# First full version of the four-layer edge-conditioned GNN kernel: slot windows over sorted edges, edge MLP, gather, scatter by one-hot matmuls, root update and layer norm

A Trainium2 kernel in raw Bass, reviewed for correctness before it was run.

## The reference

~~~python
import numpy as np
import jax
import jax.numpy as jnp
def _softmax(x, axis=-1):
    return jax.nn.softmax(x, axis=axis)
def _gelu(x):
    return jax.nn.gelu(x, approximate=True)
def _silu(x):
    return jax.nn.silu(x)
def _sigmoid(x):
    return jax.nn.sigmoid(x)
def _layernorm(x, axis=-1, eps=1e-05):
    m = jnp.mean(x, axis=axis, keepdims=True)
    v = jnp.var(x, axis=axis, keepdims=True)
    return (x - m) / jnp.sqrt(v + eps)
def _scatter_add(tgt, idx, src, axis=0):
    return tgt.at[idx].add(src)
def _segment_sum(src, seg, n):
    return jax.ops.segment_sum(src, seg, n)
kernel_name = 'mk_gnn_resnorm_d1_gnn_r32_dfb0d1'
def setup_inputs(seed: int=0):
    np.random.seed(seed)
    _w = jnp.asarray
    def _rec_inputs():
        import jax
        import jax.numpy as jnp
        _gk = jax.random.key(seed)
        x = 0.0001712 + 1 * jax.random.normal(jax.random.fold_in(_gk, 1), (3125, 16), jnp.float32)
        src = jax.random.randint(jax.random.fold_in(_gk, 2), (100000,), 0, 3125, jnp.int32)
        dst = jax.random.randint(jax.random.fold_in(_gk, 3), (100000,), 0, 3125, jnp.int32)
        _o = jnp.argsort(dst, stable=True)
        src = src[_o]
        dst = dst[_o]
        edge_attr_6 = jax.random.uniform(jax.random.fold_in(_gk, 11), (100000, 6), jnp.float32, 0.0, 1)
        return (x, src, dst, edge_attr_6)
    x, src, dst, edge_attr_6 = _rec_inputs()
    def _L0_gnn_setup():
        import jax, jax.numpy as jnp
        import numpy as np
        LATENT = 16
        KDIM = 128
        EDIM = 6
        DEPTH = 4
        N_NODES = 50000
        N_EDGES = 25000
        def _kernel_net(edge_attr, kW1, kb1, kW2, kb2, kW3, kb3):
            h = jax.nn.gelu(edge_attr @ kW1 + kb1)
            h = jax.nn.gelu(h @ kW2 + kb2)
            return h @ kW3 + kb3
        key = jax.random.key(seed)
        ks = jax.random.split(key, 12)
        inp = {'nodes': jax.random.normal(ks[0], (N_NODES, LATENT), dtype=jnp.float32), 'edge_index': jax.random.randint(ks[1], (2, N_EDGES), 0, N_NODES, dtype=jnp.int64), 'edge_attr': jax.random.uniform(ks[2], (N_EDGES, EDIM), dtype=jnp.float32), 'kW1': jax.random.normal(ks[3], (EDIM, KDIM), dtype=jnp.float32) / np.sqrt(EDIM), 'kb1': jnp.zeros((KDIM,), dtype=jnp.float32), 'kW2': jax.random.normal(ks[4], (KDIM, KDIM), dtype=jnp.float32) / np.sqrt(KDIM), 'kb2': jnp.zeros((KDIM,), dtype=jnp.float32), 'kW3': jax.random.normal(ks[5], (KDIM, LATENT * LATENT), dtype=jnp.float32) / np.sqrt(KDIM), 'kb3': jnp.zeros((LATENT * LATENT,), dtype=jnp.float32), 'root_W': jax.random.normal(ks[6], (DEPTH, LATENT, LATENT), dtype=jnp.float32) / np.sqrt(LATENT), 'root_b': jnp.zeros((DEPTH, LATENT), dtype=jnp.float32)}
        return inp
    _L0_gnn_all = _L0_gnn_setup()
    _L0_gnn_in = {k: v for k, v in _L0_gnn_all.items() if k in ('kW1', 'kb1', 'kW2', 'kb2', 'kW3', 'kb3', 'root_W', 'root_b')}
    del _L0_gnn_all
    return {'x': x, 'src': src, 'dst': dst, 'edge_attr_6': edge_attr_6, 'L0_gnn_kW1': _L0_gnn_in['kW1'], 'L0_gnn_kb1': _L0_gnn_in['kb1'], 'L0_gnn_kW2': _L0_gnn_in['kW2'], 'L0_gnn_kb2': _L0_gnn_in['kb2'], 'L0_gnn_kW3': _L0_gnn_in['kW3'], 'L0_gnn_kb3': _L0_gnn_in['kb3'], 'L0_gnn_root_W': _L0_gnn_in['root_W'], 'L0_gnn_root_b': _L0_gnn_in['root_b']}
def reference(x, src, dst, edge_attr_6, L0_gnn_kW1, L0_gnn_kb1, L0_gnn_kW2, L0_gnn_kb2, L0_gnn_kW3, L0_gnn_kb3, L0_gnn_root_W, L0_gnn_root_b):
    import jax
    import jax.numpy as jnp
    def _L0_gnn_ref(nodes, edge_attr, kW1, kb1, kW2, kb2, kW3, kb3, root_W, root_b, edge_index):
        import jax, jax.numpy as jnp
        import numpy as np
        LATENT = 16
        KDIM = 128
        EDIM = 6
        DEPTH = 4
        N_NODES = 50000
        N_EDGES = 25000
        def _kernel_net(edge_attr, kW1, kb1, kW2, kb2, kW3, kb3):
            h = jax.nn.gelu(edge_attr @ kW1 + kb1)
            h = jax.nn.gelu(h @ kW2 + kb2)
            return h @ kW3 + kb3
        src, dst = (edge_index[0], edge_index[1])
        n = nodes.shape[0]
        w = _kernel_net(edge_attr, kW1, kb1, kW2, kb2, kW3, kb3).reshape(-1, LATENT, LATENT)
        deg = jax.ops.segment_sum(jnp.ones((src.shape[0],), nodes.dtype), dst, num_segments=n)
        inv_deg = jnp.where(deg > 0, 1.0 / jnp.maximum(deg, 1.0), 0.0)[:, None]
        for i in range(DEPTH):
            msg = jnp.einsum('ei,eio->eo', nodes[src], w)
            agg = jax.ops.segment_sum(msg, dst, num_segments=n)
            agg = agg * inv_deg
            nodes = jax.nn.gelu(agg + nodes @ root_W[i] + root_b[i])
        return nodes
    edge_index = jnp.stack([src, dst])
    x = _layernorm(x + _L0_gnn_ref(x, edge_attr_6, L0_gnn_kW1, L0_gnn_kb1, L0_gnn_kW2, L0_gnn_kb2, L0_gnn_kW3, L0_gnn_kb3, L0_gnn_root_W, L0_gnn_root_b, edge_index), axis=-1)
    return x
_drawn_inputs = setup_inputs
def setup_inputs(seed=0):
    import zlib
    import numpy as np
    out = dict(_drawn_inputs(seed))
    spreads = {'L0_gnn_kb1': (0.0, 0.443),
     'L0_gnn_kb2': (0.0, 0.1),
     'L0_gnn_kb3': (0.0, 0.1),
     'L0_gnn_root_b': (0.0, 0.1)}
    factors = {'edge_attr_6': 3.866}
    for name, (base, spread) in spreads.items():
        noise = np.random.default_rng([zlib.crc32(name.encode()), seed]).standard_normal(out[name].shape)
        drawn = base * np.exp(spread * noise) if base else spread * noise
        out[name] = jnp.asarray(drawn.astype(out[name].dtype))
    for name, factor in factors.items():
        out[name] = (out[name] * factor).astype(out[name].dtype)
    return out
~~~

## The kernel

A first version; none has passed the check yet.

The kernel packs the destination-sorted edges into tiles of 128. Each tile is reduced into eight consecutive node slots, so the per-edge 16×16 weights are never formed: `h2` is contracted with slot-masked source features, and `w3` is applied afterwards per slot. Slot sums and degrees are spread to nodes by exact bf16 one-hot matmuls that accumulate in a PSUM bank for the whole pass. The edge MLP runs once and its output is kept in DRAM for the later layers. Engines are pipelined over 49 groups with hand-placed semaphores, and a fallback loop covers tiles wider than eight nodes.

~~~python
import concourse.bass as bass
from concourse import mybir
from contextlib import ExitStack
F32 = mybir.dt.float32
BF16 = mybir.dt.bfloat16
I32 = mybir.dt.int32
U32 = mybir.dt.uint32
ALU = mybir.AluOpType
ACT = mybir.ActivationFunctionType
AX = mybir.AxisListType
P = 128
TG = 16
SL = 8
NOWHERE = 1.0e6
EPS = 1e-5
def layout(n_nodes, n_edges, lat):
    lo = -(-n_nodes // P)
    hi = n_nodes // lo
    assert hi * lo == n_nodes and (lat + 1) * lo <= 512
    tiles = -(-n_edges // (P * TG)) * TG
    return dict(LO=lo, HI=hi, NT=tiles, NG=tiles // TG, RB=-(-tiles // P))
def constants(n_nodes, n_edges, lat):
    d = layout(n_nodes, n_edges, lat)
    at, cols = 0, {}
    for name, n in (("ident", P), ("slot_tile", TG), ("slot", 1), ("slots", SL),
                    ("first_of_hi", d["HI"]), ("his", d["HI"]), ("los", d["LO"])):
        cols[name] = (at, at + n)
        at += n
    return cols, at
def at_least(eng, sem, value):
    if not isinstance(value, int) or value > 0:
        eng.wait_ge(sem, value)
def gnn_kernel(nc, x, src, dst, edge_attr, kW1, kb1, kW2, kb2, kW3, kb3, root_W, root_b, consts, out):
    N, LAT = x.shape
    E, ED = edge_attr.shape
    K = kW2.shape[0]
    DEPTH = root_W.shape[0]
    d = layout(N, E, LAT)
    LO, HI, NT, NG, RB = d["LO"], d["HI"], d["NT"], d["NG"], d["RB"]
    cols, ncols = constants(N, E, LAT)
    NW = -(-N // SL)
    FULL, REST = E // P, E % P
    NL = LO * LAT
    NLD = NL + LO
    PER = TG * LAT
    CB = 8 * LAT
    NCB = -(-NL // CB)
    PAIRS = (NG - 3) // 2
    assert NG % 2 == 1 and NG >= 5 and K == P and TG * SL == P
    nodes_dram = nc.dram_tensor("nodes_scratch", (N, LAT), F32).ap()
    h2_dram = nc.dram_tensor("h2_scratch", (NG * P, TG * K), F32).ap()
    ctx = ExitStack()
    with ctx:
        def sb(name, shape, dt=F32):
            return ctx.enter_context(nc.sbuf_tensor(name, shape, dt))
        def sem(name):
            return ctx.enter_context(nc.semaphore(name))
        cst = sb("cst", [P, ncols])
        ident = cst[:, cols["ident"][0]:cols["ident"][1]]
        slot_tile = cst[:, cols["slot_tile"][0]:cols["slot_tile"][1]]
        slot = cst[:, cols["slot"][0]:cols["slot"][1]]
        slots = cst[:, cols["slots"][0]:cols["slots"][1]]
        first_of_hi = cst[:, cols["first_of_hi"][0]:cols["first_of_hi"][1]]
        his = cst[:, cols["his"][0]:cols["his"][1]]
        los = cst[:, cols["los"][0]:cols["los"][1]]
        ones = sb("ones", [P, P])
        w1 = sb("w1", [P, K])
        w2 = sb("w2", [K, K])
        w3 = sb("w3", [K, LAT * LAT])
        b3 = sb("b3", [LAT, LAT])
        b1 = sb("b1", [K, 1])
        b2 = sb("b2", [K, 1])
        root = sb("root", [P, DEPTH, P])
        rb = sb("rb", [P, DEPTH, LAT])
        rows_i = sb("rows_i", [P, 2, RB, P], I32)
        rows_f = sb("rows_f", [P, 2, RB, P])
        real = sb("real", [P, RB, P])
        least = sb("least", [P, RB])
        most = sb("most", [P, RB])
        wide = sb("wide", [P, RB])
        wide_any = sb("wide_any", [P, 1])
        flag = sb("flag", [P, 1], I32)
        diag = sb("diag", [P, RB, P])
        src_e = sb("src_e", [P, NT], U32)
        dst_e = sb("dst_e", [P, NT])
        base = sb("base", [P, NT])
        rel = sb("rel", [P, NT])
        picked = sb("picked", [P, NG, TG])
        node = sb("node", [P, NG])
        below = sb("below", [P, NG, HI])
        node_hi = sb("node_hi", [P, NG])
        node_lo = sb("node_lo", [P, NG])
        attr = [sb(f"attr{b}", [P, TG, 32]) for b in range(2)]
        attrT = sb("attrT", [P, 4 * P])
        h1 = [sb(f"h1_{b}", [K, 4 * P]) for b in range(2)]
        h2T = [sb(f"h2T_{b}", [K, 4 * P]) for b in range(2)]
        h2 = [sb(f"h2_{b}", [P, TG, K]) for b in range(2)]
        ix = [sb(f"ix{b}", [P, TG], U32) for b in range(2)]
        xe = [sb(f"xe{b}", [P, TG, LAT]) for b in range(2)]
        in_slot = [sb(f"in_slot{b}", [P, TG, SL]) for b in range(2)]
        xs = [sb(f"xs{b}", [P, TG, SL, LAT]) for b in range(2)]
        g_sb = [sb(f"g_sb{b}", [K, TG, SL, LAT]) for b in range(2)]
        xsum = sb("xsum", [LAT, P])
        part = [sb(f"part{s}", [P, LAT + 1], BF16) for s in range(3)]
        left = [sb(f"left{s}", [P, LAT]) for s in range(2)]
        hot_hi = [sb(f"hot_hi{b}", [P, HI], BF16) for b in range(2)]
        hot_lo = sb("hot_lo", [P, LO], BF16)
        spread = [sb(f"spread{b}", [P, 3, NLD], BF16) for b in range(2)]
        x0 = sb("x0", [P, LO, LAT])
        xn = sb("xn", [P, LO, LAT])
        agg = sb("agg", [P, NLD])
        inv = sb("inv", [P, LO])
        xT = sb("xT", [P, NCB, HI])
        root_l = sb("root_l", [P, P])
        rb_l = sb("rb_l", [P, LAT])
        pre = sb("pre", [P, LO, LAT])
        mean = sb("mean", [P, LO])
        var = sb("var", [P, LO])
        sq = sb("sq", [P, LO, LAT])
        bank = [ctx.enter_context(nc.psum_tensor(f"bank{i}", [P, 512], F32)) for i in range(8)]
        ps_g = bank[0:2]
        ps_agg = bank[2]
        ps_slot = bank[3][:, 0:LAT]
        ps_deg = bank[3][:, LAT:LAT + 1]
        ps_xsum = bank[3][0:LAT, P:2 * P]
        ps_attr, ps_1, ps_2, ps_t = bank[4:8]
        s_chain = sem("s_chain")
        s_load = sem("s_load")
        s_fill = sem("s_fill")
        s_rows = sem("s_rows")
        s_mm = sem("s_mm")
        s_copied = sem("s_copied")
        first_sem = [sem("attr_loaded0"), sem("attr_loaded1")]
        attr_loaded = first_sem
        attr_turned = sem("attr_turned")
        attrT_ready = sem("attrT_ready")
        mm1_done = sem("mm1_done")
        h1_ready = sem("h1_ready")
        mm2_done = sem("mm2_done")
        h2T_ready = sem("h2T_ready")
        h2_turned = sem("h2_turned")
        h2_ready = sem("h2_ready")
        h2_stored = [sem("h2_stored0"), sem("h2_stored1")]
        h2_loaded = [sem("h2_loaded0"), sem("h2_loaded1")]
        ix_ready = sem("ix_ready")
        gathered = [sem("gathered0"), sem("gathered1")]
        in_slot_ready = sem("in_slot_ready")
        xs_ready = sem("xs_ready")
        g_done = sem("g_done")
        g_copied = sem("g_copied")
        xsum_done = sem("xsum_done")
        xsum_copied = sem("xsum_copied")
        slot_done = sem("slot_done")
        hot_ready = sem("hot_ready")
        split_step = sem("split_step")
        slot_read = sem("slot_read")
        spread_ready = sem("spread_ready")
        scattered = sem("scattered")
        agg_ready = sem("agg_ready")
        every = [s_chain, s_load, s_fill, s_rows, s_mm, s_copied, *attr_loaded, attr_turned, attrT_ready,
                 mm1_done, h1_ready, mm2_done, h2T_ready, h2_turned, h2_ready, *h2_stored, *h2_loaded,
                 ix_ready, *gathered, in_slot_ready, xs_ready, g_done, g_copied, xsum_done, xsum_copied,
                 slot_done, hot_ready, split_step, slot_read, spread_ready, scattered, agg_ready]
        def clear_counts():
            with nc.Block() as block:
                @block.gpsimd
                def _(pool):
                    for s in every:
                        pool.sem_clear(s)
        def setup():
            block = ctx2.enter_context(nc.Block())
            @block.sync
            def _(sp):
                sp.dma_start(cst[:, :], consts).then_inc(s_load, 16)
                sp.dma_start(w2[:, :], kW2).then_inc(s_load, 16)
                sp.dma_start(w3[:, :], kW3).then_inc(s_load, 16)
                sp.dma_start(b3[:, :], kb3.rearrange("(i o) -> i o", i=LAT)).then_inc(s_load, 16)
                sp.dma_start(b1[:, :], kb1.rearrange("(k a) -> k a", a=1)).then_inc(s_load, 16)
                sp.dma_start(b2[:, :], kb2.rearrange("(k a) -> k a", a=1)).then_inc(s_load, 16)
                for j in range(4):
                    sp.dma_start(w1[32 * j:32 * j + ED, :], kW1).then_inc(s_load, 16)
                x_rows = x.rearrange("(h l) f -> h (l f)", l=LO)
                sp.dma_start(x0[0:HI, :, :].rearrange("p l f -> p (l f)"), x_rows).then_inc(s_load, 16)
                sp.dma_start(xn[0:HI, :, :].rearrange("p l f -> p (l f)"), x_rows).then_inc(s_load, 16)
                sp.dma_start(rb[:, :, :], root_b.rearrange("(a l) o -> a l o", a=1)
                             .to_broadcast([P, DEPTH, LAT])).then_inc(s_load, 16)
                sp.wait_ge(s_fill, 1)
                for q in range(8):
                    sp.dma_start(root[LAT * q:LAT * (q + 1), :, LAT * q:LAT * (q + 1)],
                                 root_W.rearrange("l i o -> i l o")).then_inc(s_load, 16)
                sp.wait_ge(s_fill, 3)
                for w, a in enumerate((src, dst)):
                    whole = FULL // P
                    if whole:
                        sp.dma_start(rows_i[:, w, 0:whole, :],
                                     a[0:whole * P * P].rearrange("(g r e) -> r g e", r=P, e=P)).then_inc(s_rows, 16)
                    more = FULL - whole * P
                    if more:
                        sp.dma_start(rows_i[0:more, w, whole, :],
                                     a[whole * P * P:FULL * P].rearrange("(r e) -> r e", e=P)).then_inc(s_rows, 16)
                    if REST:
                        sp.dma_start(rows_i[more:more + 1, w, whole, 0:REST],
                                     a[FULL * P:E].rearrange("(r e) -> r e", r=1)).then_inc(s_rows, 16)
                sp.wait_ge(s_load, 16 * 21)
            n_rows = 16 * 2 * (bool(FULL // P) + bool(FULL % P) + bool(REST))
            @block.gpsimd
            def _(pool):
                pool.memset(root[:, :, :], 0.0).then_inc(s_fill, 1)
                pool.memset(rows_i[:, 0, :, :], 0).then_inc(s_fill, 1)
                pool.memset(rows_i[:, 1, :, :], int(NOWHERE)).then_inc(s_fill, 1)
                pool.memset(ones[:, :], 1.0).then_inc(s_fill, 1)
                for b in range(2):
                    pool.memset(attr[b][:, :, :], 0.0)
                pool.memset(agg[:, :], 0.0)
            @block.vector
            def _(dve):
                done = [0]
                def link(ins):
                    done[0] += 1
                    ins.then_inc(s_chain, 1)
                    dve.wait_ge(s_chain, done[0])
                dve.wait_ge(s_load, 16 * 21)
                dve.wait_ge(s_rows, n_rows)
                link(nc.vector.tensor_copy(rows_f[:, :, :, :], rows_i[:, :, :, :]))
                link(nc.vector.tensor_reduce(least[:, :], rows_f[:, 1, :, :], AX.X, ALU.min))
                link(nc.vector.scalar_tensor_tensor(real[:, :, :], rows_f[:, 1, :, :], NOWHERE / 2,
                                                    rows_f[:, 1, :, :], ALU.is_lt, ALU.mult))
                link(nc.vector.tensor_reduce(most[:, :], real[:, :, :], AX.X, ALU.max))
                link(nc.vector.tensor_tensor(wide[:, :], most[:, :], least[:, :], ALU.subtract))
                link(nc.vector.tensor_scalar(wide[:, :], wide[:, :], float(SL - 1), None, ALU.is_gt))
                link(nc.vector.tensor_reduce(wide_any[:, :], wide[:, :], AX.X, ALU.add))
                for r in range(RB):
                    link(nc.vector.tensor_scalar(diag[:, r, :], ident, least[:, r:r + 1], None, ALU.mult))
                for r in range(RB):
                    n = min(P, NT - r * P)
                    at = slice(r * P, r * P + n)
                    dve.wait_ge(s_mm, r + 1)
                    nc.vector.tensor_copy(base[:, at], bank[r % 2][:, 0:n])
                    nc.vector.tensor_copy(src_e[:, at], bank[r % 2][:, P:P + n])
                    nc.vector.tensor_copy(dst_e[:, at], bank[r % 2][:, 2 * P:2 * P + n]).then_inc(s_copied, 1)
                dve.wait_ge(s_mm, RB + 1)
                nc.vector.tensor_copy(flag[:, :], bank[2][:, 0:1]).then_inc(s_copied, 1)
            @block.tensor
            def _(pe):
                pe.wait_ge(s_fill, 4)
                pe.wait_ge(s_chain, 7 + RB)
                for r in range(RB):
                    if r >= 2:
                        pe.wait_ge(s_copied, r - 1)
                    nc.tensor.matmul(bank[r % 2][:, 0:P], ones[:, :], diag[:, r, :], start=True, stop=True)
                    nc.tensor.transpose(bank[r % 2][:, P:2 * P], rows_f[:, 0, r, :], ident)
                    nc.tensor.transpose(bank[r % 2][:, 2 * P:3 * P], rows_f[:, 1, r, :], ident).then_inc(s_mm, 1)
                nc.tensor.matmul(bank[2][:, 0:1], ones[:, :], wide_any[:, :], start=True, stop=True).then_inc(s_mm, 1)
        def windows(new_base):
            with nc.Block() as block:
                @block.vector
                def _(dve):
                    done = [0]
                    def link(ins):
                        done[0] += 1
                        ins.then_inc(s_chain, 1)
                        dve.wait_ge(s_chain, done[0])
                    if new_base == "zero":
                        link(nc.vector.memset(base[:, :], 0.0))
                    if new_base == "next":
                        link(nc.vector.tensor_scalar(base[:, :], base[:, :], float(SL), None, ALU.add))
                    link(nc.vector.tensor_tensor(rel[:, :], dst_e[:, :], base[:, :], ALU.subtract))
                    link(nc.vector.tensor_tensor(picked[:, :, :], base[:, :].rearrange("p (g t) -> p g t", t=TG),
                                                 slot_tile.unsqueeze(1).to_broadcast([P, NG, TG]), ALU.mult))
                    link(nc.vector.tensor_reduce(node[:, :], picked[:, :, :], AX.X, ALU.add))
                    link(nc.vector.tensor_scalar(node[:, :], node[:, :], slot, None, ALU.add))
                    link(nc.vector.tensor_tensor(below[:, :, :], node[:, :].unsqueeze(2).to_broadcast([P, NG, HI]),
                                                 first_of_hi.unsqueeze(1).to_broadcast([P, NG, HI]), ALU.is_ge))
                    link(nc.vector.tensor_reduce(node_hi[:, :], below[:, :, :], AX.X, ALU.add))
                    link(nc.vector.tensor_scalar(node_hi[:, :], node_hi[:, :], -1.0, None, ALU.add))
                    link(nc.vector.scalar_tensor_tensor(node_lo[:, :], node_hi[:, :], -float(LO), node[:, :],
                                                        ALU.mult, ALU.add))
            clear_counts()
        def edge_pass(table, with_mlp):
            block_ctx = nc.Block()
            block = block_ctx.__enter__()
            def over_groups(eng, step):
                step(0, 0, 0)
                step(1, 1, 0)
                with eng.Fori(1, 1 + PAIRS) as h:
                    step(h * 2, 0, h)
                    step(h * 2 + 1, 1, h)
                step(NG - 1, 0, (NG - 1) // 2)
            @block.sync
            def _(sp):
                def store(g, b):
                    sp.wait_ge(h2_ready, 4 * (g + 1))
                    sp.dma_start(h2_dram[bass.ds(g * P, P), :], h2[b][:, :, :].rearrange("p t k -> p (t k)"))\
                      .then_inc(h2_stored[b], 16)
                def step(g, b, half):
                    if not with_mlp:
                        at_least(sp, g_done, 4 * (g - 1))
                        sp.dma_start(h2[b][:, :, :].rearrange("p t k -> p (t k)"),
                                     h2_dram[bass.ds(g * P, P), :]).then_inc(h2_loaded[b], 16)
                        return
                    at_least(sp, attr_turned, g - 1)
                    if isinstance(g, int) and g == NG - 1:
                        t = FULL - g * TG
                        if t:
                            sp.dma_start(attr[b][:, 0:t, 0:ED], edge_attr[g * TG * P:FULL * P, :]
                                         .rearrange("(t e) f -> e t f", e=P)).then_inc(attr_loaded[b], 16)
                        if REST:
                            sp.dma_start(attr[b][0:REST, t, 0:ED], edge_attr[FULL * P:E, :]).then_inc(attr_loaded[b], 16)
                    else:
                        sp.dma_start(attr[b][:, :, 0:ED], edge_attr[bass.ds(g * (TG * P), TG * P), :]
                                     .rearrange("(t e) f -> e t f", e=P)).then_inc(attr_loaded[b], 16)
                    if not isinstance(g, int) or g >= 1:
                        store(g - 1, 1 - b)
                over_groups(sp, step)
                if with_mlp:
                    store(NG - 1, 0)
                    sp.wait_ge(h2_stored[0], 16 * (NG - NG // 2))
                    sp.wait_ge(h2_stored[1], 16 * (NG // 2))
            last_loads = 16 * (bool(FULL - (NG - 1) * TG) + bool(REST))
            @block.gpsimd
            def _(pool):
                def step(g, b, half):
                    at_least(pool, gathered[b], half * (16 * TG))
                    nc.gpsimd.tensor_copy(ix[b][:, :], src_e[:, bass.ds(g * TG, TG)]).then_inc(ix_ready, 1)
                    pool.wait_ge(ix_ready, g + 1)
                    at_least(pool, xs_ready, g - 1)
                    at_least(pool, xsum_done, g - 1)
                    for t in range(TG):
                        pool.indirect_dma_start(out=xe[b][:, t, :], out_offset=None, in_=table,
                                                in_offset=bass.IndirectOffsetOnAxis(ap=ix[b][:, t:t + 1], axis=0))\
                            .then_inc(gathered[b], 16)
                over_groups(pool, step)
            @block.scalar
            def _(act):
                def step(g, b, half):
                    if with_mlp:
                        for n in range(5):
                            if n < 4:
                                i = g * 4 + n
                                act.wait_ge(mm1_done, i + 1)
                                at_least(act, mm2_done, i - 1)
                                nc.scalar.activation(h1[n % 2][:, :], ps_1[:, :], ACT.Gelu_apprx_tanh,
                                                     bias=b1[:, :]).then_inc(h1_ready, 1)
                            if n > 0:
                                i, m = g * 4 + (n - 1), n - 1
                                act.wait_ge(mm2_done, i + 1)
                                at_least(act, h2_turned, i - 1)
                                nc.scalar.activation(h2T[m % 2][:, :], ps_2[:, :], ACT.Gelu_apprx_tanh,
                                                     bias=b2[:, :]).then_inc(h2T_ready, 1)
                    at_least(act, slot_done, g - 1)
                    for j in range(4):
                        act.wait_ge(g_done, g * 4 + (j + 1))
                        nc.scalar.copy(g_sb[b][:, 4 * j:4 * j + 4, :, :].rearrange("k t s i -> k (t s i)"),
                                       ps_g[j % 2][:, :]).then_inc(g_copied, 1)
                    act.wait_ge(xsum_done, g + 1)
                    at_least(act, slot_done, g)
                    nc.scalar.copy(xsum[:, :], ps_xsum).then_inc(xsum_copied, 1)
                over_groups(act, step)
            @block.vector
            def _(dve):
                steps = 5
                def spread_slots(g, b):
                    at_least(dve, scattered, g - 1)
                    nc.vector.tensor_scalar(hot_hi[b][:, :], his, node_hi[:, bass.ds(g, 1)], None, ALU.is_equal)
                    at_least(dve, spread_ready, g)
                    nc.vector.tensor_scalar(hot_lo[:, :], los, node_lo[:, bass.ds(g, 1)], None,
                                            ALU.is_equal).then_inc(hot_ready, 1)
                    dve.wait_ge(slot_done, g + 1)
                    nc.vector.tensor_copy(part[0][:, :], bank[3][:, 0:LAT + 1]).then_inc(split_step, 1)
                    dve.wait_ge(split_step, g * steps + 1)
                    nc.vector.tensor_tensor(left[0][:, :], ps_slot, part[0][:, 0:LAT], ALU.subtract)\
                        .then_inc(split_step, 1)
                    dve.wait_ge(split_step, g * steps + 2)
                    nc.vector.tensor_copy(part[1][:, 0:LAT], left[0][:, :]).then_inc(split_step, 1)
                    dve.wait_ge(split_step, g * steps + 3)
                    nc.vector.tensor_tensor(left[1][:, :], left[0][:, :], part[1][:, 0:LAT], ALU.subtract)\
                        .then_inc(split_step, 1)
                    dve.wait_ge(split_step, g * steps + 4)
                    nc.vector.tensor_copy(part[2][:, 0:LAT], left[1][:, :]).then_inc(split_step, 1)
                    dve.wait_ge(split_step, g * steps + 5)
                    dve.wait_ge(hot_ready, g + 1)
                    for s in range(3):
                        nc.vector.tensor_tensor(
                            spread[b][:, s, 0:NL].rearrange("p (l o) -> p l o", o=LAT),
                            hot_lo[:, :].unsqueeze(2).to_broadcast([P, LO, LAT]),
                            part[s][:, 0:LAT].unsqueeze(1).to_broadcast([P, LO, LAT]), ALU.mult)
                    nc.vector.tensor_tensor(spread[b][:, 0, NL:NLD], hot_lo[:, :],
                                            part[0][:, LAT:LAT + 1].to_broadcast([P, LO]), ALU.mult)\
                        .then_inc(spread_ready, 1)
                def step(g, b, half):
                    first = isinstance(g, int) and g == 0
                    if with_mlp:
                        dve.wait_ge(attr_turned, g + 1)
                        at_least(dve, mm1_done, g * 4)
                        nc.vector.tensor_copy(attrT[:, :], ps_attr[:, :]).then_inc(attrT_ready, 1)
                    if not first:
                        spread_slots(g - 1, 1 - b)
                    if with_mlp:
                        at_least(dve, g_done, 4 * (g - 1))
                        at_least(dve, h2_stored[b], half * 16)
                        for j in range(4):
                            dve.wait_ge(h2_turned, g * 4 + (j + 1))
                            nc.vector.tensor_copy(
                                h2[b][:, :, :].rearrange("p (q j) k -> p j q k", j=4)[:, j, :, :],
                                ps_t[:, :].rearrange("p (q k) -> p q k", k=K)).then_inc(h2_ready, 1)
                    at_least(dve, xsum_done, g - 1)
                    at_least(dve, g_done, 4 * (g - 1))
                    nc.vector.tensor_tensor(in_slot[b][:, :, :],
                                            rel[:, bass.ds(g * TG, TG)].unsqueeze(2).to_broadcast([P, TG, SL]),
                                            slots.unsqueeze(1).to_broadcast([P, TG, SL]), ALU.is_equal)\
                        .then_inc(in_slot_ready, 1)
                    dve.wait_ge(in_slot_ready, g + 1)
                    dve.wait_ge(gathered[b], half * (16 * TG) + 16 * TG)
                    for q in range(4):
                        t = slice(4 * q, 4 * q + 4)
                        last = nc.vector.tensor_tensor(
                            xs[b][:, t, :, :],
                            xe[b][:, t, :].unsqueeze(2).to_broadcast([P, 4, SL, LAT]),
                            in_slot[b][:, t, :].unsqueeze(3).to_broadcast([P, 4, SL, LAT]), ALU.mult)
                    last.then_inc(xs_ready, 1)
                over_groups(dve, step)
                spread_slots(NG - 1, 0)
                dve.wait_ge(scattered, NG)
                nc.vector.tensor_tensor(agg[0:HI, :], agg[0:HI, :], ps_agg[0:HI, 0:NLD], ALU.add)
            @block.tensor
            def _(pe):
                def mlp(g, b, half):
                    if isinstance(g, int) and g == NG - 1:
                        pe.wait_ge(attr_loaded[b], half * 16 + last_loads)
                    else:
                        pe.wait_ge(attr_loaded[b], half * 16 + 16)
                    at_least(pe, attrT_ready, g)
                    for q in range(4):
                        last = nc.tensor.transpose(ps_attr[:, P * q:P * (q + 1)],
                                                   attr[b][:, 4 * q:4 * q + 4, :].rearrange("p t f -> p (t f)"), ident)
                    last.then_inc(attr_turned, 1)
                    pe.wait_ge(attrT_ready, g + 1)
                    for n in range(6):
                        if n < 4:
                            i = g * 4 + n
                            at_least(pe, h1_ready, i)
                            nc.tensor.matmul(ps_1[:, :], w1[32 * n:32 * n + ED, :], attrT[32 * n:32 * n + ED, :],
                                             start=True, stop=True).then_inc(mm1_done, 1)
                        if 1 <= n < 5:
                            i, m = g * 4 + (n - 1), n - 1
                            pe.wait_ge(h1_ready, i + 1)
                            at_least(pe, h2T_ready, i)
                            nc.tensor.matmul(ps_2[:, :], w2[:, :], h1[m % 2][:, :],
                                             start=True, stop=True).then_inc(mm2_done, 1)
                        if n >= 2:
                            i, m = g * 4 + (n - 2), n - 2
                            pe.wait_ge(h2T_ready, i + 1)
                            at_least(pe, h2_ready, i)
                            for q in range(4):
                                last = nc.tensor.transpose(ps_t[:, P * q:P * (q + 1)],
                                                           h2T[m % 2][:, P * q:P * (q + 1)], ident)
                            last.then_inc(h2_turned, 1)
                def scatter(g, b):
                    pe.wait_ge(spread_ready, g + 1)
                    known = isinstance(g, int)
                    for s in range(3):
                        n = NLD if s == 0 else NL
                        last = nc.tensor.matmul(ps_agg[0:HI, 0:n], hot_hi[b][:, :], spread[b][:, s, 0:n],
                                                start=known and g == 0 and s == 0,
                                                stop=known and g == NG - 1 and s == 2)
                    last.then_inc(scattered, 1)
                def step(g, b, half):
                    if with_mlp:
                        mlp(g, b, half)
                        pe.wait_ge(h2_ready, 4 * (g + 1))
                    else:
                        pe.wait_ge(h2_loaded[b], half * 16 + 16)
                    pe.wait_ge(xs_ready, g + 1)
                    for j in range(4):
                        at_least(pe, g_copied, g * 4 + (j - 1))
                        for t in range(4):
                            last = nc.tensor.matmul(ps_g[j % 2][:, P * t:P * (t + 1)], h2[b][:, 4 * j + t, :],
                                                    xs[b][:, 4 * j + t, :, :].rearrange("p s i -> p (s i)"),
                                                    start=True, stop=True)
                        last.then_inc(g_done, 1)
                    at_least(pe, xsum_copied, g)
                    for t in range(TG):
                        last = nc.tensor.matmul(ps_xsum[:, SL * t:SL * (t + 1)], xe[b][:, t, :], in_slot[b][:, t, :],
                                                start=True, stop=True)
                    last.then_inc(xsum_done, 1)
                    if not (isinstance(g, int) and g == 0):
                        scatter(g - 1, 1 - b)
                    at_least(pe, split_step, g * 5)
                    nc.tensor.matmul(ps_deg, in_slot[b][:, :, :].rearrange("p t s -> p (t s)"), ones[:, 0:1],
                                     start=True, stop=True)
                    pe.wait_ge(g_copied, g * 4 + 4)
                    for i in range(LAT):
                        nc.tensor.matmul(ps_slot, g_sb[b][:, :, :, i].rearrange("k t s -> k (t s)"), w3[:, LAT * i:LAT * (i + 1)],
                                         start=(i == 0), stop=False)
                    pe.wait_ge(xsum_copied, g + 1)
                    nc.tensor.matmul(ps_slot, xsum[:, :], b3[:, :], start=False, stop=True).then_inc(slot_done, 1)
                over_groups(pe, step)
                scatter(NG - 1, 0)
            block_ctx.__exit__(None, None, None)
            clear_counts()
        def update(layer):
            with nc.Block() as block:
                @block.vector
                def _(dve):
                    done = [0]
                    def link(ins):
                        done[0] += 1
                        ins.then_inc(s_chain, 1)
                        dve.wait_ge(s_chain, done[0])
                    nc.vector.tensor_copy(root_l[:, :], root[:, bass.ds(layer, 1), :].rearrange("p a c -> p (a c)"))
                    nc.vector.tensor_copy(rb_l[:, :], rb[:, bass.ds(layer, 1), :].rearrange("p a c -> p (a c)"))\
                        .then_inc(s_copied, 1)
                    for c in range(NCB):
                        n = min(CB, NL - c * CB)
                        dve.wait_ge(s_mm, c + 1)
                        nc.vector.tensor_copy(xT[0:n, c, :], bank[c % 2][0:n, 0:HI]).then_inc(s_copied, 1)
                    link(nc.vector.tensor_scalar(inv[0:HI, :], agg[0:HI, NL:NLD], 1.0, None, ALU.max))
                    link(nc.vector.reciprocal(inv[0:HI, :], inv[0:HI, :]))
                    link(nc.vector.tensor_tensor(pre[0:HI, :, :],
                                                 agg[0:HI, 0:NL].rearrange("p (l o) -> p l o", o=LAT),
                                                 inv[0:HI, :].unsqueeze(2).to_broadcast([HI, LO, LAT]), ALU.mult))
                    link(nc.vector.memset(agg[:, :], 0.0))
                    dve.wait_ge(s_mm, 2 * NCB)
                    link(nc.vector.tensor_tensor(pre[0:HI, :, :], pre[0:HI, :, :],
                                                 bank[2][0:HI, 0:NL].rearrange("p (l o) -> p l o", o=LAT), ALU.add))
                    dve.wait_ge(s_copied, 1)
                    link(nc.vector.tensor_tensor(pre[0:HI, :, :], pre[0:HI, :, :],
                                                 rb_l[0:HI, :].unsqueeze(1).to_broadcast([HI, LO, LAT]), ALU.add))
                @block.tensor
                def _(pe):
                    xn_f = xn[:, :, :].rearrange("p l f -> p (l f)")
                    for c in range(NCB):
                        n = min(CB, NL - c * CB)
                        if c >= 2:
                            pe.wait_ge(s_copied, c)
                        nc.tensor.transpose(bank[c % 2][0:n, 0:HI], xn_f[0:HI, c * CB:c * CB + n],
                                            ident[0:HI, 0:HI]).then_inc(s_mm, 1)
                    for c in range(NCB):
                        n = min(CB, NL - c * CB)
                        pe.wait_ge(s_copied, c + 2)
                        nc.tensor.matmul(bank[2][0:HI, c * CB:c * CB + n], xT[0:n, c, :], root_l[0:n, 0:n],
                                         start=True, stop=True).then_inc(s_mm, 1)
                @block.scalar
                def _(act):
                    act.wait_ge(s_chain, 6)
                    nc.scalar.activation(xn[0:HI, :, :], pre[0:HI, :, :], ACT.Gelu_apprx_tanh).then_inc(s_load, 1)
                @block.sync
                def _(sp):
                    sp.wait_ge(s_load, 1)
                    sp.dma_start(nodes_dram.rearrange("(h l) f -> h (l f)", l=LO),
                                 xn[0:HI, :, :].rearrange("p l f -> p (l f)")).then_inc(s_rows, 16)
                    sp.wait_ge(s_rows, 16)
            clear_counts()
        def finish():
            with nc.Block() as block:
                @block.vector
                def _(dve):
                    done = [0]
                    def link(ins):
                        done[0] += 1
                        ins.then_inc(s_chain, 1)
                        dve.wait_ge(s_chain, done[0])
                    y, m, v = pre[0:HI, :, :], mean[0:HI, :], var[0:HI, :]
                    wide3 = [HI, LO, LAT]
                    link(nc.vector.tensor_tensor(y, x0[0:HI, :, :], xn[0:HI, :, :], ALU.add))
                    link(nc.vector.tensor_reduce(m, y, AX.X, ALU.add))
                    link(nc.vector.tensor_scalar(m, m, 1.0 / LAT, None, ALU.mult))
                    link(nc.vector.tensor_tensor(y, y, m.unsqueeze(2).to_broadcast(wide3), ALU.subtract))
                    link(nc.vector.tensor_tensor(sq[0:HI, :, :], y, y, ALU.mult))
                    link(nc.vector.tensor_reduce(v, sq[0:HI, :, :], AX.X, ALU.add))
                    link(nc.vector.tensor_scalar(v, v, 1.0 / LAT, EPS, ALU.mult, ALU.add))
                    dve.wait_ge(s_mm, 1)
                    link(nc.vector.reciprocal(v, mean[0:HI, :]))
                    link(nc.vector.tensor_tensor(y, y, v.unsqueeze(2).to_broadcast(wide3), ALU.mult))
                @block.scalar
                def _(act):
                    act.wait_ge(s_chain, 7)
                    nc.scalar.activation(mean[0:HI, :], var[0:HI, :], ACT.Sqrt).then_inc(s_mm, 1)
                @block.sync
                def _(sp):
                    sp.wait_ge(s_chain, 9)
                    sp.dma_start(out.rearrange("(h l) f -> h (l f)", l=LO),
                                 pre[0:HI, :, :].rearrange("p l f -> p (l f)")).then_inc(s_rows, 16)
                    sp.wait_ge(s_rows, 16)
        ctx2 = ExitStack()
        with ctx2:
            setup()
        clear_counts()
        general = nc.values_load(flag[0:1, 0:1], min_val=0, max_val=RB * P)
        def other_windows(table):
            with nc.If(general > 0):
                with nc.Fori(1, NW):
                    windows("next")
                    edge_pass(table, False)
        def first_window():
            with nc.If(general > 0):
                windows("zero")
        windows("given")
        first_window()
        edge_pass(x, True)
        other_windows(x)
        update(0)
        with nc.Fori(1, DEPTH) as layer:
            first_window()
            edge_pass(nodes_dram, False)
            other_windows(nodes_dram)
            update(layer)
        finish()
_INS = ['x', 'src', 'dst', 'edge_attr_6', 'L0_gnn_kW1', 'L0_gnn_kb1', 'L0_gnn_kW2', 'L0_gnn_kb2',
        'L0_gnn_kW3', 'L0_gnn_kb3', 'L0_gnn_root_W', 'L0_gnn_root_b']
def constant_table(n_nodes, n_edges, lat):
    import numpy as np
    d = layout(n_nodes, n_edges, lat)
    cols, n = constants(n_nodes, n_edges, lat)
    p = np.arange(P)
    table = np.zeros((P, n), np.float32)
    for name, v in (("ident", np.eye(P)),
                    ("slot_tile", p[:, None] // SL == np.arange(TG)[None]),
                    ("slot", (p % SL)[:, None]),
                    ("slots", np.arange(SL)[None]),
                    ("first_of_hi", d["LO"] * np.arange(d["HI"])[None]),
                    ("his", np.arange(d["HI"])[None]),
                    ("los", np.arange(d["LO"])[None])):
        table[:, cols[name][0]:cols[name][1]] = v
    return table
def kernel(**inputs):
    import numpy as np
    import concourse.bacc as bacc
    from concourse.bass_utils import run_bass_kernel_spmd
    nc = bacc.Bacc("TRN2", target_bir_lowering=False, num_devices=1)
    n, lat = inputs['x'].shape
    arrays, args = {}, []
    named = [(k, np.ascontiguousarray(inputs[k])) for k in _INS]
    named.append(("constants", constant_table(n, inputs['src'].shape[0], lat)))
    for name, a in named:
        arrays[f"in_{name}_dram"] = a
        args.append(nc.dram_tensor(f"in_{name}_dram", a.shape, mybir.dt.from_np(a.dtype), kind="ExternalInput").ap())
    out = nc.dram_tensor("out_0_dram", (n, lat), F32, kind="ExternalOutput").ap()
    gnn_kernel(nc, *args, out)
    r = run_bass_kernel_spmd(nc, [arrays], core_ids=[0])
    return r.results[0]["out_0_dram"]
~~~

## The check

The check is the build for the chip, then a run in the instruction-level simulator with its race detector on. The run must end, and the outputs must be finite and agree with the reference within bounds. The ways it can end:

A. it passes
B. a data race: two accesses to the same memory (SBUF, PSUM or DRAM) that nothing orders, a PSUM bank conflict among them
C. a semaphore race: a wait that different increments can meet, or an increment or clear that is not ordered with a wait and can change what the wait sees
D. deadlock or hang: instructions wait on each other for ever, whether the build finds the cycle, the simulator stops, or the run times out
E. NaN or inf turns up in an output or on the way
F. wrong values: finite, but they differ from the reference by more than the check allows
G. a read of memory that was never written or still holds another tile's data, or an access out of bounds
H. the build refuses the kernel: no space, an operand or instruction that the hardware rules do not allow, or a check of the builder such as low-precision accumulation
I. the chip stops the program with an error

## The review, before the run

Sizes: LO=25, HI=125, NT=784, NG=49, RB=7, PAIRS=23, NLD=425, NCB=4. SBUF needs roughly 155 KB per partition, and PSUM uses exactly eight banks.

**Bank 3 (least trusted).** Three regions share this bank: `ps_slot` (columns 0–15), `ps_deg` (column 16) and `ps_xsum = bank[3][0:LAT, P:2 * P]`.
- DVE reads of slot and degree are safe. PE waits `xs_ready, g + 1` before the xsum matmuls, and DVE raises it only after `spread_slots(g - 1)`. `at_least(pe, split_step, g * 5)` guards `ps_deg` as well.
- The ACT read is not safe. ACT runs `nc.scalar.copy(xsum[:, :], ps_xsum)` after `xsum_done` reaches g+1. After raising that count PE does not wait for the copy. It issues the `ps_deg` matmul, waits `g_copied, g * 4 + 4`, and issues sixteen `ps_slot` matmuls.
- Only then comes `pe.wait_ge(xsum_copied, g + 1)`. That wait protects the SBUF operand of the bias matmul and not the bank.
- At g=0 there is no scatter and the `split_step` wait is skipped, so `ps_deg` follows the xsum matmuls immediately, just as ACT is released.
- If ACT is late, its fourth `g_sb` copy releases the slot matmuls just before its own xsum copy.
- The columns are disjoint, but the bank and partitions 0–15 are shared. The Trainium skill's PSUM page says a TensorE write and a ScalarE read in one bank and quadrant collide even at different columns.
- Nothing orders the pair, in any group of any pass.

**Other banks, safe.** `ps_g` alternates and waits for the copy two back. `ps_attr`, `ps_1`, `ps_2` and `ps_t` each wait for the previous reader's count. `ps_agg` has one start (g=0, s=0) over all 425 columns, and nothing else uses bank 2 during the pass. In bank 3 no other start falls inside the `ps_slot` accumulation.

**Counts, safe.**
- `s_load` gets 21 DMAs, `n_rows` is 96, and the setup chain reaches 14 = 7 + RB.
- `gathered[b]` gains 256 per group. Pool waits `half * 256` before reissue, so rounds cannot mix.
- The last group's attribute load is two DMAs (13 tiles plus 32 rows), matched by `last_loads` = 32.
- The store totals are 25×16 and 24×16.
- Update reaches `s_copied` 5, `s_mm` 8 and `s_chain` 6. Finish reaches 9.
- Clears sit in their own block between passes, assuming a block exit joins the engines.

**Deadlock.** The n=0..5 software pipeline of PE, ACT and DVE was traced. Each wait is met by an earlier step, and the drain `spread_slots(48)` then `scatter(48)` closes.

**Buffer reuse.** `xe`, `xs`, `h2`, `g_sb`, `xsum`, `hot_hi` and `spread` all wait on the consumer two groups back, or one back when single. `in_slot` is read by `ps_deg` after `xsum_done`, but DVE has waited for the previous group's `slot_done` before rewriting it.

**Uninitialised reads.** `attr`, `root`, `agg` and the row padding are filled first. `nodes_dram` and `h2_dram` are written before any read. Padding tiles give rel=0, but their node number near 1e6 matches no `los`, so they add nothing.

**Indices and numerics.** Tile 4q+n stays consistent through `attrT`, the MLP and the `h2` rearrange. `w3` slices follow i*16+o. A three-part bf16 split keeps about 24 bits, and degrees up to 128 are exact. At mean degree 32 no 128-edge tile should span more than eight nodes, so the fallback should be skipped.

**Build doubts.** Matmul operands start at partition 96. A [P,1] scalar operand has a register offset (`node_hi[:, bass.ds(g, 1)]`). The skill's TensorE page allows start 96; the dynamic scalar is not settled by anything visible.

Chances: A 12%, B 62%, C 4%, D 4%, E 1%, F 4%, G 2%, H 10%, I 1%.

Forecast: B.

## The result

The version failed with a data race.

~~~text
PsumBankConflict: PSUM bank conflict (core 0): Activation READ(bank3) and the earlier PE WRITE(bank3) both use PSUM bank 3, partitions 0-31, and nothing orders them: the earlier instruction is PE instruction #92 and engine Activation is only synchronized with PE instructions through #82. Two engines may not access one 2048-byte PSUM bank within the same 32-partition quadrant at the same time, reads included and whether or not their bytes overlap (here partitions 0-127 on PE and 0-15 on Activation): the bank is one single-ported RAM per partition and the hardware does not arbitrate. On trn2 the NEFF runs to completion and NRT reports TRAINIUM_NC_ERROR_TYPE_PSUM_COLLISION (NRT_EXEC_COMPLETED_WITH_ERR, code 1004), a colliding read can return corrupted data and a colliding Activation or DVE write is mostly dropped; measured for every pairing of a PE write, an Activation read or write and a DVE read or write in one block, clean across quadrants and across banks. Order the two with a semaphore wait, or put them on different banks. (neuron-cc's scheduler fences such pairs, in a pass concourse does not run; Tile serializes the accesses to each PSUM bank.)
Prior Instruction I-1402 :  PE Matmult out=[dt.float32@bank3_set:[[512, 128], [1, 16]]] in=[dt.float32@w3_set+128:[[256, 128], [1, 16]], dt.float32@g_sb0_set+8:[[2048, 128], [16, 128]]] start_tensor_calc=False stop_tensor_calc=False tile_size=(128, 128) tile_position=(0, 0) 
Current Instruction I-832 : ACT TensorCopy wait:S[xsum_done]>=1 out=[dt.float32@xsum_set:[[128, 16], [1, 128]]] in=[dt.float32@bank3_set+128:[[512, 16], [1, 128]]]  update:S[xsum_copied]++1
~~~

## The repair

A later version passed the same check. Against the failing version:

~~~diff
--- before.py
+++ after.py
@@ -79,10 +79,12 @@
         most = sb("most", [P, RB])
         wide = sb("wide", [P, RB])
         wide_any = sb("wide_any", [P, 1])
+        narrow = sb("narrow", [P, 1])
         flag = sb("flag", [P, 1], I32)
         diag = sb("diag", [P, RB, P])
         src_e = sb("src_e", [P, NT], U32)
         dst_e = sb("dst_e", [P, NT])
+        base0 = sb("base0", [P, NT])
         base = sb("base", [P, NT])
         rel = sb("rel", [P, NT])
         picked = sb("picked", [P, NG, TG])
@@ -122,7 +124,7 @@
         ps_agg = bank[2]
         ps_slot = bank[3][:, 0:LAT]
         ps_deg = bank[3][:, LAT:LAT + 1]
-        ps_xsum = bank[3][0:LAT, P:2 * P]
+        ps_xsum = bank[4][0:LAT, 0:P]
         ps_attr, ps_1, ps_2, ps_t = bank[4:8]
         s_chain = sem("s_chain")
         s_load = sem("s_load")
@@ -165,6 +167,7 @@
             with nc.Block() as block:
                 @block.gpsimd
                 def _(pool):
+                    pool.dma_reset()
                     for s in every:
                         pool.sem_clear(s)
         def setup():
@@ -235,11 +238,13 @@
                     n = min(P, NT - r * P)
                     at = slice(r * P, r * P + n)
                     dve.wait_ge(s_mm, r + 1)
-                    nc.vector.tensor_copy(base[:, at], bank[r % 2][:, 0:n])
+                    nc.vector.tensor_copy(base0[:, at], bank[r % 2][:, 0:n])
                     nc.vector.tensor_copy(src_e[:, at], bank[r % 2][:, P:P + n])
                     nc.vector.tensor_copy(dst_e[:, at], bank[r % 2][:, 2 * P:2 * P + n]).then_inc(s_copied, 1)
                 dve.wait_ge(s_mm, RB + 1)
-                nc.vector.tensor_copy(flag[:, :], bank[2][:, 0:1]).then_inc(s_copied, 1)
+                link(nc.vector.tensor_copy(flag[:, :], bank[2][:, 0:1]))
+                link(nc.vector.tensor_scalar(narrow[:, :], bank[2][:, 0:1], 0.5, None, ALU.is_lt))
+                nc.vector.tensor_scalar(base0[:, :], base0[:, :], narrow[:, :], None, ALU.mult)
             @block.tensor
             def _(pe):
                 pe.wait_ge(s_fill, 4)
@@ -260,8 +265,8 @@
                         done[0] += 1
                         ins.then_inc(s_chain, 1)
                         dve.wait_ge(s_chain, done[0])
-                    if new_base == "zero":
-                        link(nc.vector.memset(base[:, :], 0.0))
+                    if new_base == "first":
+                        link(nc.vector.tensor_copy(base[:, :], base0[:, :]))
                     if new_base == "next":
                         link(nc.vector.tensor_scalar(base[:, :], base[:, :], float(SL), None, ALU.add))
                     link(nc.vector.tensor_tensor(rel[:, :], dst_e[:, :], base[:, :], ALU.subtract))
@@ -330,6 +335,8 @@
                                                 in_offset=bass.IndirectOffsetOnAxis(ap=ix[b][:, t:t + 1], axis=0))\
                             .then_inc(gathered[b], 16)
                 over_groups(pool, step)
+                pool.wait_ge(gathered[0], (NG - NG // 2) * 16 * TG)
+                pool.wait_ge(gathered[1], (NG // 2) * 16 * TG)
             @block.scalar
             def _(act):
                 def step(g, b, half):
@@ -430,6 +437,7 @@
                     else:
                         pe.wait_ge(attr_loaded[b], half * 16 + 16)
                     at_least(pe, attrT_ready, g)
+                    at_least(pe, xsum_copied, g)
                     for q in range(4):
                         last = nc.tensor.transpose(ps_attr[:, P * q:P * (q + 1)],
                                                    attr[b][:, 4 * q:4 * q + 4, :].rearrange("p t f -> p (t f)"), ident)
@@ -592,16 +600,12 @@
                 with nc.Fori(1, NW):
                     windows("next")
                     edge_pass(table, False)
-        def first_window():
-            with nc.If(general > 0):
-                windows("zero")
-        windows("given")
-        first_window()
+                windows("first")
+        windows("first")
         edge_pass(x, True)
         other_windows(x)
         update(0)
         with nc.Fori(1, DEPTH) as layer:
-            first_window()
             edge_pass(nodes_dram, False)
             other_windows(nodes_dram)
             update(layer)
~~~

## Which parts matter

Each of these was run through the same check:

- the repair without its part at lines 333 to 433 (from `@block.scalar`) of the failing version: passed the check
- only the part of the repair at lines 86 to 125 (from `base = sb("base", [P, NT])`) of the failing version: deadlocked ("DeadlockException: Deadlock detected! / simulate(): machine quiescent with 10 timeline(s) still parked — deadlock: /   core 0 I-3646: parked on Pool's wait for descriptor-ring space: semaphore 121 is at 1024 and must reach 7424, the software DGE's count for a DMA issued earlier. If it was cleared without a dma_reset, or decremented other than by inc_swdge_sem(mode="sub"), Pool hangs here on hardware too.")
- the repair without its part at lines 168 to 238 (from `for s in every:`) of the failing version: read memory that it had not written, or went out of bounds ("RuntimeError: Attempt to read data for sbuf tensor base0 (id: 28) accessed memory that's uninitialized")
- the repair without its part at lines 242 to 264 (from `nc.vector.tensor_copy(flag[:, :], bank[2][:, 0:1]).then_inc(s_copied, `) of the failing version: read memory that it had not written, or went out of bounds ("RuntimeError: Attempt to read data for sbuf tensor base (id: 29) accessed memory that's uninitialized")
- the repair without its part at lines 595 to 604 (from `def first_window():`) of the failing version: read memory that it had not written, or went out of bounds ("RuntimeError: Attempt to read data for sbuf tensor base (id: 29) accessed memory that's uninitialized")
- only the part of the repair at lines 82 to 82 (from `flag = sb("flag", [P, 1], I32)`) of the failing version: failed with a data race, as before

## Why

**The fault.** Three PSUM regions lie in bank 3: `ps_slot = bank[3][:, 0:LAT]`, `ps_deg = bank[3][:, LAT:LAT + 1]` and `ps_xsum = bank[3][0:LAT, P:2 * P]`. In each group PE fills `ps_xsum` and raises `xsum_done`. It then writes `ps_deg`, waits `pe.wait_ge(g_copied, g * 4 + 4)` and issues the sixteen `ps_slot` matmuls. Only after those comes `pe.wait_ge(xsum_copied, g + 1)`.

ACT reads the bank with `nc.scalar.copy(xsum[:, :], ps_xsum)` after `act.wait_ge(xsum_done, g + 1)` and `at_least(act, slot_done, g)`, the second of which concerns the previous group. Nothing orders that read with the degree and slot matmuls of the same group. The columns differ, but the bank and partitions 0–31 are the same.

**The message.** `wait:S[xsum_done]>=1` makes this group 0. PE's setup issues 7×3+1 = 22 instructions. Group 0 adds 4 attribute transposes, 8 MLP matmuls, 16 `h2T` transposes, 16 `ps_g` matmuls and 16 xsum matmuls. That makes 82, the number through which ACT is synchronized. The degree matmul is then #83 and the slot matmul i=8 is #92. The printed operands agree: `w3_set+128` is 16×8 and `g_sb0_set+8` is column i=8. The degree matmul and slot matmuls 0–7 are unordered with the read as well; the message names one pair.

**The cure.** `ps_xsum = bank[4][0:LAT, 0:P]` takes the region out of bank 3. With the part that holds this line as the only change (its other line merely declares `base0`), the conflict no longer stopped the run, which went on to a deadlock. This is a real cure. Bank 4 is shared with `ps_attr`, but PE waits `attrT_ready, g + 1` (DVE's read is over) before it writes xsum. It waits `xsum_copied, g + 1` at the end of a step, before the next group's transposes.

The added `at_least(pe, xsum_copied, g)` therefore repeats a wait PE has already made. The run without lines 333 to 433 drops it, together with the two closing `gathered` waits, and passed. Neither is needed for the check.

**A second fault, hidden behind the first.** That deadlock has Pool waiting for semaphore 121 to reach 7424 while it stands at 1024. A pass raises `gathered[0]` by 25×256 = 6400, and 7424 − 1024 = 6400. For `gathered[1]` a pass gives 6144, which does not fit. In code order the first pass gathers, `clear_counts` zeroes the semaphore, and Pool issues gathers in the next edge pass that runs. There Pool waits on a software count that still includes the cleared 6400. The holder is no other engine: Pool's own earlier `pool.sem_clear(s)` removed those counts, and nothing raises them again.

`pool.dma_reset()` is the remedy the message points to. No run isolates it: its part also holds the write of `base0`, and leaving the part out failed on unwritten `base0` instead.

**The rest.** `base0`, `narrow` and `windows("first")` rework how the first window's base is kept. Leaving out any of three parts of that rework left `base0` or `base` unwritten, which shows only that the parts belong together. Adding `narrow` alone left the race as it was.

The smallest repair the evidence suggests is the `ps_xsum` line plus `pool.dma_reset()`; it was not run, so whether the rework of the base is also needed is not shown. Moving the `xsum_copied` wait above the degree matmul should also remove the race, at the price of PE waiting for ACT (not run).

## On a chip

Yes, whenever the two accesses overlap in time: the Trainium skill's PSUM page reports a TensorE write against a ScalarE read in one bank and quadrant raising `PSUM_COLLISION` (status 1004) even at disjoint columns, and colliding readers mostly getting wrong data. Here that could corrupt `xsum`, and through it the `b3` term of the messages. The tool message likewise gives code 1004 and says that a colliding read can return corrupted data; no run on a chip is shown.

## The review in hindsight

The deciding step was right: the review saw that `pe.wait_ge(xsum_copied, g + 1)` "protects the SBUF operand of the bias matmul and not the bank". It named both unordered PE writes. Its path by which a late ACT meets the slot matmuls matches the reported pair, an xsum copy against a slot matmul of group 0.

There is a real flaw elsewhere. The review settled the clears with "Clears sit in their own block between passes, assuming a block exit joins the engines", and gave D 4% after tracing only the waits written in the kernel. The bank change alone then deadlocked. The code shows `clear_counts` zeroing `gathered`, the completion semaphores of Pool's indirect DMAs, between passes that each add 6400 to `gathered[0]`. That should have raised the question whether the software DGE keeps its own count across the clear. That it does, and that `dma_reset` has to go with the clear, comes from the tool message and is not visible in the failing code.

The build doubts about partition 96 and the dynamic scalar were unfounded: both forms remain in the version that passed.

## What to carry to other kernels

When regions with different readers are packed into one PSUM bank, list every engine's accesses per bank and quadrant, and find a wait for each cross-engine pair; disjoint columns do not help, as the tool message states. A wait that guards the copied SBUF data may come too late to guard the bank it was copied from. When kernel code clears a semaphore that software DMAs increment, check that the DMA count is reset with it: the tool message here warns of a hang otherwise. Removing the first reported fault does not show that the rest is sound.
